# A change to a kernel

A Trainium2 kernel in raw Bass. Each change is traced through the code before it is run; then its result is given, and at the end why.

## The inputs

The reference program's inputs, by name, type and shape:

~~~text
dense_ctx: float32 [1024, 16]
ids: int32 [1024, 39]
tbl_0: float32 [125000, 16]
tbl_1: float32 [1000, 16]
tbl_2: float32 [1250, 16]
tbl_3: float32 [1000, 16]
tbl_4: float32 [1000, 16]
tbl_5: float32 [1000, 16]
tbl_6: float32 [125000, 16]
tbl_7: float32 [1000, 16]
tbl_8: float32 [125000, 16]
tbl_9: float32 [1250, 16]
tbl_10: float32 [12500, 16]
tbl_11: float32 [1000, 16]
tbl_12: float32 [12500, 16]
tbl_13: float32 [125000, 16]
tbl_14: float32 [125000, 16]
tbl_15: float32 [1250, 16]
tbl_16: float32 [1000, 16]
tbl_17: float32 [12500, 16]
tbl_18: float32 [1250, 16]
tbl_19: float32 [12500, 16]
tbl_20: float32 [12500, 16]
tbl_21: float32 [1000, 16]
tbl_22: float32 [1000, 16]
tbl_23: float32 [1250, 16]
tbl_24: float32 [1000, 16]
tbl_25: float32 [1000, 16]
tbl_26: float32 [1000, 16]
tbl_27: float32 [1000, 16]
tbl_28: float32 [1000, 16]
tbl_29: float32 [12500, 16]
tbl_30: float32 [125000, 16]
tbl_31: float32 [1000, 16]
tbl_32: float32 [125000, 16]
tbl_33: float32 [125000, 16]
tbl_34: float32 [1000, 16]
tbl_35: float32 [12500, 16]
tbl_36: float32 [1250, 16]
tbl_37: float32 [125000, 16]
tbl_38: float32 [125000, 16]
W_top1: float32 [272, 512]
b_top1: float32 [512]
W_top2: float32 [512, 256]
b_top2: float32 [256]
W_top3: float32 [256, 1]
L0_rec_w0: float32 [39, 39, 128]
L0_rec_w1: float32 [39, 64, 128]
L0_rec_w2: float32 [39, 64, 128]
L0_rec_b0: float32 [128]
L0_rec_b1: float32 [128]
L0_rec_b2: float32 [128]
~~~

## The kernel

This version passes the check below. Parts that the changes do not touch are left out, as marked.

~~~python
from contextlib import ExitStack
import concourse.bass as bass
from concourse import mybir
P = 128
F32 = mybir.dt.float32
F32R = mybir.dt.float32r
I32 = mybir.dt.int32
ALU = mybir.AluOpType
ACT = mybir.ActivationFunctionType
AX = mybir.AxisListType
BATCH, FIELDS, DIM = 1024, 39, 16
SIZE = 128
HALF = SIZE // 2
DENSE, TOP1, TOP2 = 16, 512, 256
BT = 32
COLS = BT * DIM
TILES = BATCH // BT
QUAD = P // BT
PADDED = 40
FETCHES = PADDED // QUAD
FETCH_SLOTS = 4
DELTAS = PADDED // 2 + 1
REP0 = 3
ROWS0 = REP0 * PADDED
CH0 = DELTAS // REP0
SAVED_ROWS = PADDED + PADDED // 2
FIELD_PARTS = ((0, 32), (32, 8))
R, C = 8, 16
NI = PADDED // R
NJ = HALF // C
WIDTH = NJ
GROUPS = (2, NI, NI)
GROUP_LIST = [(layer, g) for layer in range(3) for g in range(GROUPS[layer])]
KIND = (("W", "W"), ("P", "V", "P", "W", "V"), ("P", "P", "V", "W", "P"))
SPLIT_OF = [[g for g in range(GROUPS[layer]) if KIND[layer][g] != "W"] for layer in range(3)]
WHOLE_OF = [[g for g in range(GROUPS[layer]) if KIND[layer][g] == "W"] for layer in range(3)]
KEPT = [(0, 0), (1, 0), (0, 1), (1, 2), (1, 3), (2, 0), (2, 1), (2, 3), (2, 4)]
BY_POOL = [(layer, g) for layer, g in GROUP_LIST if KIND[layer][g] == "P"]
BY_VECTOR = [(layer, g) for layer, g in GROUP_LIST if KIND[layer][g] == "V"]
RING = 4
HALVES = 2
WIDE = WIDTH // HALVES
PARTS = 2
BANKS = 3
TOP_N = 256
TOP_TILES = TOP_N // BT
TOPS = BATCH // TOP_N
def chunks_of(layer, g):
    return range(WIDTH * g, min(WIDTH * g + WIDTH, CH0 if layer == 0 else NI * NJ))
def there(s, layer):
    return 0 <= s - layer < TILES
def by_last(s, layer, g):
    return (s, layer, g) == (TILES + 1, 2, 4)
def in_turn(members, slots):
    slot, held, order = {}, {}, []
    for s in range(TILES + 2):
        for layer, g in members:
            if there(s, layer):
                slot[s, layer, g] = len(order) % slots
                held[s, layer, g] = order[-slots] if len(order) >= slots else None
                order.append((s, layer, g))
    return slot, held
PROD_SLOT, PROD_HELD = in_turn(KEPT, RING)
PART_SLOT, PART_HELD = in_turn(BY_POOL, PARTS)
HALF_HELD = in_turn(BY_VECTOR, 1)[1]
PRODUCTS = ((0, 0, 0), (1, 2, 2), (0, 1, 0), (0, 0, 1), (0, 1, 1), (0, 1, 2), (0, 1, 3), (0, 1, 1), (0, 2, 0),
            (0, 1, 4), (0, 2, 1), (0, 1, 4), (0, 2, 3), (0, 2, 2), (0, 2, 4))
PRODUCTS_LAST = (((1, 2, 2), (0, 1, 0), (0, 1, 1), (0, 1, 2), (0, 1, 3), (0, 1, 1), (0, 2, 0), (0, 1, 4), (0, 1, 4),
                  (0, 2, 1), (0, 2, 3), (0, 2, 2), (0, 2, 4), (0, 2, 2)),
                 ((0, 2, 0), (0, 2, 1), (0, 2, 3), (0, 2, 2), (0, 2, 4), (0, 2, 2)))
def left_factors():
    uses = [(s - back, layer, g if layer else 0) for s in range(TILES + 2)
            for back, layer, g in (PRODUCTS if s < TILES else PRODUCTS_LAST[s - TILES]) if there(s - back, layer)]
    last = {at: n for n, at in enumerate(uses)}
    number, bank, held, holding = {}, {}, {}, [None] * BANKS
    for at in uses:
        if at not in number:
            k = min(range(BANKS), key=lambda m: -1 if holding[m] is None else last[holding[m]])
            number[at], bank[at], held[at] = len(number), k, holding[k]
            holding[k] = at
    return number, bank, held
SLICE_NUMBER, SLICE_BANK, SLICE_HELD = left_factors()
def top_piece(s):
    b, piece = divmod(s - 3, TOP_TILES)
    return (b - 1, piece) if b >= 1 and piece < 4 and s < TILES else (None, None)
def count(at):
    return at[0] - at[1] + 1
def count_half(at, half):
    return HALVES * (at[0] - at[1]) + half + 1
def build(nc, table, ids, bases, w0a, w0b, w1, w2, w1s, w2s, biases, dense_t, wt1, wt1d, wt2, wt3, out):
    ctx = ExitStack()
    with ctx:
        def sb(name, shape, dt=F32):
            return ctx.enter_context(nc.sbuf_tensor(name, shape, dt))
        def pb(name, shape):
            return ctx.enter_context(nc.psum_tensor(name, shape, F32))
        def sem(name):
            return ctx.enter_context(nc.semaphore(name))
        n_split = [WIDTH * len(SPLIT_OF[layer]) for layer in range(3)]
        w0_sb = sb("w0_sb", [ROWS0, CH0, SIZE])
        w_sb = [None] + [sb(f"w{layer}_sb", [P, NI * NJ - n_split[layer], SIZE]) for layer in (1, 2)]
        w_hi = [None] + [sb(f"w{layer}_hi", [P, n_split[layer], SIZE], F32R) for layer in (1, 2)]
        w_lo = [None] + [sb(f"w{layer}_lo", [P, n_split[layer], SIZE], F32R) for layer in (1, 2)]
# ... lines 104 to 110 left out
        gathered = sb("gathered", [P, FETCH_SLOTS, FETCHES, DIM])
        x0_left = sb("x0_left", [ROWS0, COLS])
        x0_rot = sb("x0_rot", [ROWS0, CH0, COLS])
        x0_spread = sb("x0_spread", [P, 2, NI, COLS])
# ... lines 115 to 117 left out
        prod = sb("prod", [P, RING, WIDTH, COLS])
        hi = sb("hi", [P, PARTS, WIDTH, COLS], F32R)
        lo = sb("lo", [P, PARTS, WIDTH, COLS], F32R)
        half_hi = sb("half_hi", [P, HALVES, WIDE, COLS], F32R)
        half_lo = sb("half_lo", [P, HALVES, WIDE, COLS], F32R)
        def staged(layer):
            flat = prod[:, 1 + layer].rearrange("p c n -> p (c n)")
            return flat[:, 0:n_split[layer] * SIZE].rearrange("p (c n) -> p c n", n=SIZE)
        w0b_sb = x2_spread[:].rearrange("p j n -> p (j n)")[0:ROWS0, 0:CH0 * SIZE].rearrange(
            "p (c n) -> p c n", n=SIZE)
        direct = sb("direct", [P, 3, COLS])
        direct2 = sb("direct2", [P, 2, COLS])
        base_sb = direct2[:, 0, 0:TILES * FETCHES].bitcast(I32)
        pooled = sb("pooled", [P, 2, 2, TOP_N])
        h1 = sb("h1", [P, TOP1 // P, TOP_N])
        h2 = h1[:, 0:TOP2 // P, :]
        y = h1[0:1, TOP1 // P - 1, :]
        z = [pb(f"z{layer}", [SIZE, COLS]) for layer in range(3)]
        top_ps = z[0][:].rearrange("p (m n) -> p m n", n=TOP_N)
        half_prod = pb("half_prod", [P, WIDE, COLS])
        x0_slice = pb("x0_slice", [P, BANKS, COLS])
        ids_landed = sem("ids_landed")
        ids_ready = sem("ids_ready")
        w0_landed = sem("w0_landed")
        w0_summed = sem("w0_summed")
        stage_landed = sem("stage_landed")
        hi_weights = sem("hi_weights")
        lo_weights = sem("lo_weights")
        w_landed = sem("w_landed")
# ... lines 147 to 149 left out
        rows_gathered = [sem(f"rows_gathered{k}") for k in range(FETCH_SLOTS)]
        x0_saved = [sem(f"x0_saved{k}") for k in range(2)]
        left_landed = sem("left_landed")
        rot_landed = [sem(f"rot{g}_landed") for g in range(GROUPS[0])]
        slice_landed = [[sem(f"slice{i}_landed{k}") for i in range(NI)] for k in range(2)]
# ... lines 155 to 158 left out
        slice_made = sem("slice_made")
        made = {at: sem(f"made{at[0]}{at[1]}") for at in KEPT}
        used = {at: sem(f"used{at[0]}{at[1]}") for at in KEPT}
# ... lines 162 to 171 left out
        left_z = [sem(f"left_z{layer}") for layer in range(3)]
# ... lines 173 to 181 left out
        y_done = sem("y_done")
        y_ready = sem("y_ready")
        out_written = sem("out_written")
        x0_dram = nc.dram_tensor("x0_dram", (TILES, SAVED_ROWS, COLS), F32, kind="Internal")
        x1_dram = nc.dram_tensor("x1_dram", (TILES, HALF, COLS), F32, kind="Internal")
        x2_dram = nc.dram_tensor("x2_dram", (TILES, HALF, COLS), F32, kind="Internal")
        block = ctx.enter_context(nc.Block())
        @block.sync
        def _(sp):
            def save_x0(t):
                slot = t % FETCH_SLOTS
                sp.wait_ge(rows_gathered[slot], 16 * FETCHES * (t // FETCH_SLOTS + 1))
                for first, n in ((0, FETCHES), (PADDED, FETCHES // 2)):
                    dst = bass.AP(x0_dram, (t * SAVED_ROWS + first) * COLS,
                                  [[DIM, P], [QUAD * COLS, n], [1, DIM]])
                    sp.dma_start(dst, gathered[:, slot, 0:n, :]).then_inc(x0_saved[t % 2], 16)
            def rotate_x0(t):
                sp.wait_ge(x0_saved[t % 2], 32 * (t // 2 + 1))
                for g in range(GROUPS[0]):
                    if t > 0:
                        sp.wait_ge(made[0, g], t)
                    c0, n = chunks_of(0, g)[0], len(chunks_of(0, g))
                    for h, m in FIELD_PARTS:
                        rows = slice(h * REP0, (h + m) * REP0)
                        if g == 0:
                            src = bass.AP(x0_dram, (t * SAVED_ROWS + h) * COLS, [[COLS, m], [0, REP0], [1, COLS]])
                            sp.dma_start(x0_left[rows, :], src).then_inc(left_landed, 16)
                        src = bass.AP(x0_dram, (t * SAVED_ROWS + h + c0) * COLS,
                                      [[COLS, m], [CH0 * COLS, REP0], [1, n * COLS]])
                        sp.dma_start(x0_rot[rows, c0:c0 + n, :].rearrange("p c n -> p (c n)"), src).then_inc(
                            rot_landed[g], 16)
            def spread_x0(t, slices):
                for i in slices:
                    if t >= 2:
                        sp.wait_ge(slice_made, SLICE_NUMBER[t, 2, i] + 1)
                    src = bass.AP(x0_dram, (t * SAVED_ROWS + i) * COLS, [[0, C], [NI * COLS, R], [1, COLS]])
                    sp.dma_start(x0_spread[:, t % 2, i, :], src).then_inc(slice_landed[t % 2][i], 16)
            def spread_x1(t):
                if t > 0:
                    sp.wait_ge(half_made[1, 4], HALVES * t)
                sp.wait_ge(x1_saved, 16 * (t + 1))
                src = bass.AP(x1_dram, t * HALF * COLS, [[NJ * COLS, C], [0, R], [1, NJ * COLS]])
                sp.dma_start(x1_spread[:].rearrange("p j n -> p (j n)"), src).then_inc(x1_landed, 16)
            def spread_x2(t):
                last = t == TILES - 1
                if last:
                    sp.wait_ge(half_made[1, 4], HALVES * TILES)
                elif t > 0:
                    sp.wait_ge(half_made[2, 2], HALVES * t)
                sp.wait_ge(x2_saved, 16 * (t + 1))
                src = bass.AP(x2_dram, t * HALF * COLS, [[NJ * COLS, C], [0, R], [1, NJ * COLS]])
                dst = x1_spread if last else x2_spread
                sp.dma_start(dst[:].rearrange("p j n -> p (j n)"), src).then_inc(x2_landed, 16)
            sp.dma_start(idx[:], ids).then_inc(ids_landed, 16)
            sp.dma_start(base_sb, bases).then_inc(ids_landed, 16)
            sp.dma_start(w0_sb[:], w0a).then_inc(w0_landed, 16)
            sp.dma_start(w0b_sb, w0b).then_inc(w0_landed, 16)
            save_x0(0)
            rotate_x0(0)
            save_x0(1)
            for s in range(TILES + 2):
                if s + 1 < TILES:
                    rotate_x0(s + 1)
                if s < TILES:
                    spread_x0(s, (0, 1))
                    spread_x1(s)
                if s + 2 < TILES:
                    save_x0(s + 2)
                if s < TILES:
                    spread_x0(s, (2, 3, 4))
                if 0 <= s - 1 < TILES:
                    spread_x2(s - 1)
# ... lines 254 to 260 left out
        def _(pool):
            def fetch(t, which):
                if t >= TILES:
                    return
                slot = t % FETCH_SLOTS
                if t >= FETCH_SLOTS and which[0] == 0:
                    pool.wait_ge(x0_saved[t % 2], 32 * ((t - FETCH_SLOTS) // 2 + 1))
                for k in which:
                    pool.indirect_dma_start(gathered[:, slot, k, :], None, table,
                                            bass.IndirectOffsetOnAxis(idx[:, t * FETCHES + k:t * FETCHES + k + 1], 0)
                                            ).then_inc(rows_gathered[slot], 16)
            def lo_part(s, layer, g):
                if there(s, layer) and not by_last(s, layer, g):
                    at = (s, layer, g)
                    slot, held = PART_SLOT[at], PART_HELD[at]
                    if held is not None:
                        pool.wait_ge(used[held[1:]], count(held))
                    pool.wait_ge(hi_made[layer, g], count(at))
                    nc.gpsimd.tensor_tensor(lo[:, slot], prod[:, PROD_SLOT[at]], hi[:, slot],
                                            ALU.subtract).then_inc(lo_made[layer, g], 1)
            pool.wait_ge(ids_ready, 1)
            for t in range(3):
                fetch(t, range(FETCHES))
            for s in range(TILES + 2):
                lo_part(s, 1, 0)
                fetch(s + 3, range(0, 2))
                lo_part(s, 1, 2)
                fetch(s + 3, range(2, 4))
                lo_part(s, 2, 0)
                fetch(s + 3, range(4, 6))
                lo_part(s, 2, 1)
                fetch(s + 3, range(6, 8))
                lo_part(s, 2, 4)
                fetch(s + 3, range(8, 10))
        @block.tensor
        def _(pe):
            def begin(s, layer):
                if s > layer:
                    pe.wait_ge(left_z[layer], s - layer)
                b, piece = top_piece(s - 1) if layer == 0 else (None, None)
                if piece == 0:
                    pe.wait_ge(h1_ready, 4 * b + 2)
                elif piece == 1:
                    pe.wait_ge(h1_ready, 4 * (b + 1))
                elif piece == 2:
                    pe.wait_ge(h2_ready, 2 * (b + 1))
                elif piece == 3:
                    pe.wait_ge(y_ready, b + 1)
            def whole(s, layer, g, start=False, stop=False):
                if there(s, layer):
                    if start:
                        begin(s, layer)
                    rows, chunks, slot = ROWS0 if layer == 0 else P, chunks_of(layer, g), PROD_SLOT[s, layer, g]
                    pe.wait_ge(made[layer, g], s - layer + 1)
                    for c in chunks:
                        k = c % WIDTH
                        w = w0_sb[:, c, :] if layer == 0 else w_sb[layer][:, WHOLE_OF[layer].index(g) * WIDTH + k, :]
                        mm = nc.tensor.matmul(z[layer][:], w, prod[0:rows, slot, k, :],
                                              start=(start and k == 0), stop=(stop and c == chunks[-1]))
                    mm.then_inc(used[layer, g], 1)
            def high(s, layer, g, start=False):
                if there(s, layer):
                    if start:
                        begin(s, layer)
                    slot = PART_SLOT[s, layer, g]
                    pe.wait_ge(hi_made[layer, g], s - layer + 1)
                    for k in range(WIDTH):
                        n = SPLIT_OF[layer].index(g) * WIDTH + k
                        nc.tensor.matmul(z[layer][:], w_lo[layer][:, n, :], hi[:, slot, k, :],
                                         start=(start and k == 0), stop=False)
                        mm = nc.tensor.matmul(z[layer][:], w_hi[layer][:, n, :], hi[:, slot, k, :],
                                              start=False, stop=False)
                    mm.then_inc(high_used[layer, g], 1)
            def low(s, layer, g, stop=False):
                if there(s, layer):
                    slot = PART_SLOT[s, layer, g]
                    if by_last(s, layer, g):
                        pe.wait_ge(last_lo_made, 1)
                    else:
                        pe.wait_ge(lo_made[layer, g], s - layer + 1)
                    for k in range(WIDTH):
                        n = SPLIT_OF[layer].index(g) * WIDTH + k
                        mm = nc.tensor.matmul(z[layer][:], w_hi[layer][:, n, :], lo[:, slot, k, :],
                                              start=False, stop=(stop and k == WIDTH - 1))
                    mm.then_inc(used[layer, g], 1)
            def half_high(s, layer, g, half):
                if there(s, layer):
                    pe.wait_ge(half_hi_made[layer, g], count_half((s, layer), half))
                    for k in range(WIDE):
                        n = SPLIT_OF[layer].index(g) * WIDTH + half * WIDE + k
                        nc.tensor.matmul(z[layer][:], w_lo[layer][:, n, :], half_hi[:, half, k, :],
                                         start=False, stop=False)
                        mm = nc.tensor.matmul(z[layer][:], w_hi[layer][:, n, :], half_hi[:, half, k, :],
                                              start=False, stop=False)
                    mm.then_inc(half_high_used[layer, g], 1)
            def half_low(s, layer, g, half, stop=False):
                if there(s, layer):
                    pe.wait_ge(half_lo_made[layer, g], count_half((s, layer), half))
                    for k in range(WIDE):
                        n = SPLIT_OF[layer].index(g) * WIDTH + half * WIDE + k
                        mm = nc.tensor.matmul(z[layer][:], w_hi[layer][:, n, :], half_lo[:, half, k, :],
                                              start=False, stop=(stop and k == WIDE - 1))
                    mm.then_inc(half_low_used[layer, g], 1)
            def top1(b, half):
                if half == 0:
                    pe.wait_ge(direct_summed, TOP_TILES * (b + 1))
                    pe.wait_ge(direct2_summed, TOP_TILES * (b + 1))
                    pe.wait_ge(dense_landed[b % 2], 16 * (b // 2 + 1))
                else:
                    pe.wait_ge(h1_ready, 4 * b + 2)
                pe.wait_ge(left_z[0], min(TOP_TILES * (b + 1) + 4 + half, TILES))
                for k in range(2):
                    cols = slice((2 * half + k) * P, (2 * half + k + 1) * P)
                    for q in range(2):
                        nc.tensor.matmul(top_ps[:, k, :], wt1_sb[:, q, cols], pooled[:, b % 2, q, :],
                                         start=(q == 0), stop=False)
                    mm = nc.tensor.matmul(top_ps[:, k, :], wt1d_sb[:, cols], dense_sb[:, b % 2, :],
                                          start=False, stop=True)
                mm.then_inc(h1_done, 1)
            def top2(b):
                pe.wait_ge(h1_ready, 4 * (b + 1))
                pe.wait_ge(left_z[0], min(TOP_TILES * (b + 1) + 6, TILES))
                for m in range(TOP2 // P):
                    for k in range(TOP1 // P):
                        mm = nc.tensor.matmul(top_ps[:, m, :], wt2_sb[:, k, m * P:(m + 1) * P], h1[:, k, :],
                                              start=(k == 0), stop=(k == TOP1 // P - 1))
                mm.then_inc(h2_done, 1)
            def top3(b):
                pe.wait_ge(h2_ready, 2 * (b + 1))
                pe.wait_ge(left_z[0], min(TOP_TILES * (b + 1) + 7, TILES))
                for k in range(TOP2 // P):
                    mm = nc.tensor.matmul(top_ps[0:1, 0, :], wt3_sb[:, k:k + 1], h2[:, k, :],
                                          start=(k == 0), stop=(k == TOP2 // P - 1))
                mm.then_inc(y_done, 1)
# ... lines 395 to 425 left out
            def last_top3(b):
                for k in range(TOP2 // P):
                    if k == 0:
                        pe.wait_ge(h2_ready, 2 * b + 1)
                    else:
                        pe.wait_ge(last_ready, 3)
                    mm = nc.tensor.matmul(z[0][0:1, 0:TOP_N], wt3_sb[:, k:k + 1], h2[:, k, :],
                                          start=(k == 0), stop=(k == TOP2 // P - 1))
                mm.then_inc(y_done, 1)
            pe.wait_ge(w0_summed, 1)
            pe.wait_ge(lo_weights, 2)
            pe.wait_ge(w_landed, 32)
            pe.wait_ge(top_landed, 64)
            for s in range(TILES):
# ... lines 440 to 520 left out
        def _(dve):
            def factors(s, layer, g, chunks):
                if layer == 0:
                    dve.wait_ge(rot_landed[g], 16 * len(FIELD_PARTS) * (s + 1))
                    rows, right = ROWS0, x0_rot[:, chunks[0]:chunks[-1] + 1, :]
                else:
                    dve.wait_ge((x1_landed, x2_landed)[layer - 1], 16 * (s - layer + 1))
                    j = chunks[0] % NJ
                    spread = x1_spread if layer == 1 or s == TILES + 1 else x2_spread
                    rows, right = P, spread[:, j:j + len(chunks), :]
                at = (s, layer, g if layer else 0)
                dve.wait_ge(slice_made, SLICE_NUMBER[at] + 1)
                bank = SLICE_BANK[at]
                return x0_slice[0:rows, bank:bank + 1, :].to_broadcast([rows, len(chunks), COLS]), right
            def product(s, layer, g):
                if there(s, layer):
                    held, chunks, slot = PROD_HELD[s, layer, g], chunks_of(layer, g), PROD_SLOT[s, layer, g]
                    if held is not None:
                        dve.wait_ge((lo_made if held[1:] in BY_POOL else used)[held[1:]], count(held))
                    left, right = factors(s, layer, g, chunks)
                    nc.vector.tensor_tensor(prod[0:ROWS0 if layer == 0 else P, slot, 0:len(chunks), :],
                                            left, right, ALU.mult).then_inc(made[layer, g], 1)
            def half_product(s, layer, g, half):
                if there(s, layer):
                    held = (s, layer, g) if half else HALF_HELD[s, layer, g]
                    if held is not None:
                        dve.wait_ge(half_lo_made[held[1:]], count_half(held, 1 - half))
                    left, right = factors(s, layer, g, chunks_of(layer, g)[half * WIDE:(half + 1) * WIDE])
                    nc.vector.tensor_tensor(half_prod[:], left, right, ALU.mult).then_inc(half_made[layer, g], 1)
            def half_lo_part(s, layer, g, half):
                if there(s, layer):
                    held = HALF_HELD[s, layer, g]
                    if held is not None:
                        dve.wait_ge(half_low_used[held[1:]], count_half(held, half))
                    dve.wait_ge(half_hi_made[layer, g], count_half((s, layer), half))
                    nc.vector.tensor_tensor(half_lo[:, half], half_prod[:], half_hi[:, half],
                                            ALU.subtract).then_inc(half_lo_made[layer, g], 1)
            def last_lo_part(s, layer, g):
                at = (s, layer, g)
                slot, held = PART_SLOT[at], PART_HELD[at]
                dve.wait_ge(used[held[1:]], count(held))
                dve.wait_ge(hi_made[layer, g], count(at))
                nc.vector.tensor_tensor(lo[:, slot], prod[:, PROD_SLOT[at]], hi[:, slot],
                                        ALU.subtract).then_inc(last_lo_made, 1)
# ... lines 565 to 574 left out
            def sum_direct2(t):
                if not 0 <= t < TILES:
                    return
                b, k = divmod(t, TOP_TILES)
                dve.wait_ge(left_z[2], t + 1)
                nc.vector.tensor_reduce(pooled[:, b % 2, 1, k * BT:(k + 1) * BT],
                                        direct2[:, t % 2, :].rearrange("p (b d) -> p b d", d=DIM),
                                        AX.X, ALU.add).then_inc(direct2_summed, 1)
            dve.wait_ge(ids_landed, 32)
            nc.vector.tensor_tensor(idx[:], idx[:], base_sb, ALU.add).then_inc(ids_ready, 1)
            dve.wait_ge(w0_landed, 32)
            nc.vector.tensor_tensor(w0_sb[:], w0_sb[:], w0b_sb, ALU.add).then_inc(w0_summed, 1)
            for layer in (1, 2):
                dve.wait_ge(hi_weights, layer)
                nc.vector.tensor_tensor(w_lo[layer][:], staged(layer), w_hi[layer][:],
                                        ALU.subtract).then_inc(lo_weights, 1)
            dve.wait_ge(lo_weights, 2)
            for s in range(TILES):
                product(s, 0, 0)
                half_product(s - 1, 2, 2, 1)
# ... lines 595 to 652 left out
            def relu(dst, src, col):
                nc.vector.tensor_scalar(dst, src, bias_sb[:, col:col + 1], 0.0, ALU.add, ALU.max).then_inc(last_ready, 1)
# ... lines 655 to 662 left out
        def _(act):
            def take_slice(s, layer, g):
                if there(s, layer):
                    at, t = (s, layer, g), s - layer
                    bank, held = SLICE_BANK[at], SLICE_HELD[at]
                    if layer == 0:
                        act.wait_ge(left_landed, 16 * len(FIELD_PARTS) * (t + 1))
                    else:
                        act.wait_ge(slice_landed[t % 2][g], 16 * (t // 2 + 1))
                    if held is not None:
                        if held[1:] in BY_VECTOR:
                            act.wait_ge(half_made[held[1:]], count_half(held, HALVES - 1))
                        else:
                            act.wait_ge(made[0, 1] if held[1] == 0 else made[held[1:]], count(held))
                    if layer == 0:
                        nc.scalar.copy(x0_slice[0:ROWS0, bank, :], x0_left[:]).then_inc(slice_made, 1)
                    else:
                        nc.scalar.copy(x0_slice[:, bank, :], x0_spread[:, t % 2, g, :]).then_inc(slice_made, 1)
            def hi_part(s, layer, g):
                if there(s, layer):
                    at = (s, layer, g)
                    slot, held = PART_SLOT[at], PART_HELD[at]
                    act.wait_ge(made[layer, g], count(at))
                    if held is not None:
                        act.wait_ge(high_used[held[1:]], count(held))
                        act.wait_ge(lo_made[held[1:]], count(held))
                    nc.scalar.copy(hi[:, slot], prod[:, PROD_SLOT[at]]).then_inc(hi_made[layer, g], 1)
            def half_hi_part(s, layer, g, half):
                if there(s, layer):
                    held = HALF_HELD[s, layer, g]
                    act.wait_ge(half_made[layer, g], count_half((s, layer), half))
                    if held is not None:
                        act.wait_ge(half_high_used[held[1:]], count_half(held, half))
                    nc.scalar.copy(half_hi[:, half], half_prod[:]).then_inc(half_hi_made[layer, g], 1)
            def leave(s, layer):
# ... lines 698 to 701 left out
                if layer == 2:
                    if t < TILES - 1:
                        act.wait_ge(used[2, 4], t + 1)
                    else:
                        act.wait_ge(half_low_used[2, 2], HALVES * TILES)
                    if t >= 2:
                        act.wait_ge(direct2_summed, t - 1)
                    nc.scalar.activation(direct2[:, t % 2, :], zl[:], ACT.Relu, bias=b).then_inc(left_z[2], 1)
                    return
                if layer == 0:
                    act.wait_ge(used[0, 1], t + 1)
                else:
                    act.wait_ge(half_low_used[1, 4], HALVES * (t + 1))
# ... lines 715 to 726 left out
            def relu_top(src, dst, done, count, ready, col):
                act.wait_ge(done, count)
                for k in range(2):
                    nc.scalar.activation(dst[:, k, :], src[:, k, :], ACT.Relu,
                                         bias=bias_sb[:, col + k:col + k + 1]).then_inc(ready, 1)
            def relu_top1(b, half):
                if b > 0 and half == 1:
                    act.wait_ge(out_written, 16 * b)
                relu_top(top_ps, h1[:, 2 * half:2 * half + 2, :], h1_done, 2 * b + half + 1, h1_ready, 3 + 2 * half)
            def relu_top2(b):
                relu_top(top_ps, h2, h2_done, b + 1, h2_ready, 3 + TOP1 // P)
            def give_y(b):
                act.wait_ge(y_done, b + 1)
                nc.scalar.copy(y, top_ps[0:1, 0, :]).then_inc(y_ready, 1)
                act.wait_ge(y_ready, b + 1)
                act.dma_start(out[b * TOP_N:(b + 1) * TOP_N].rearrange("b o -> o b"), y).then_inc(out_written, 16)
            act.wait_ge(ids_landed, 32)
            act.dma_start(staged(1), w1s).then_inc(stage_landed, 16)
            act.dma_start(staged(2), w2s).then_inc(stage_landed, 16)
            act.dma_start(bias_sb[:], biases).then_inc(bias_landed, 16)
            act.dma_start(w_sb[1][:], w1).then_inc(w_landed, 16)
            act.dma_start(w_sb[2][:], w2).then_inc(w_landed, 16)
            for dst, src in ((wt1_sb, wt1), (wt1d_sb, wt1d), (wt2_sb, wt2), (wt3_sb, wt3)):
                act.dma_start(dst[:], src).then_inc(top_landed, 16)
            for b in range(2):
                act.dma_start(dense_sb[:, b, :], dense_t[:, b * TOP_N:(b + 1) * TOP_N]).then_inc(dense_landed[b], 16)
            act.wait_ge(stage_landed, 32)
            for layer in (1, 2):
                nc.scalar.copy(w_hi[layer][:], staged(layer)).then_inc(hi_weights, 1)
            act.wait_ge(bias_landed, 16)
            take_slice(0, 0, 0)
            for s in range(TILES):
                b, piece = top_piece(s)
                half_hi_part(s - 1, 2, 2, 1)
# ... lines 761 to 839 left out
def kernel(**inputs):
# ... lines 841 to 845 left out
    first_row = np.cumsum([0] + [len(t) for t in tables])
    fields = np.concatenate([np.arange(FIELDS), np.zeros(PADDED - FIELDS, np.int64)])
    def by_fetch(v):
        return v.reshape(TILES, BT, FETCHES, QUAD).transpose(3, 1, 0, 2).reshape(P, TILES * FETCHES)
    ids = by_fetch(given["ids"][:, fields])
    bases = by_fetch(np.broadcast_to(first_row[fields].astype(given["ids"].dtype), (BATCH, PADDED)))
    w0 = given["L0_rec_w0"]
# ... lines 853 to 862 left out
    def spread_weights(w):
        padded = np.zeros((R * NI, HALF, SIZE), w.dtype)
        padded[:FIELDS] = w
        return padded.reshape(R, NI, C, NJ, SIZE).transpose(2, 0, 1, 3, 4).reshape(P, NI, NJ, SIZE)
    def pick(w, groups):
        return w[:, groups].reshape(P, len(groups) * NJ, SIZE)
    def swap(w, axis):
        return np.concatenate([w.take(range(HALF, SIZE), axis), w.take(range(HALF), axis)], axis)
    def columns(v):
        return v.reshape(-1, P).T
# ... lines 873 to 895 left out
    aps = {k: nc.dram_tensor(k, v.shape, mybir.dt.from_np(v.dtype), kind="ExternalInput").ap()
           for k, v in arrays.items()}
    out = nc.dram_tensor("out", (BATCH, 1), F32, kind="ExternalOutput").ap()
# ... lines 899 to 902 left out
~~~

## The check

Each version is built for the chip and then run in the instruction-level simulator with its race detector on. The run must end, and the outputs must be finite and agree with the reference within bounds. A version can fail by a data race, a semaphore race, a deadlock, NaN or inf, wrong values, a read of memory that it has not written, or a refusal by the build. The simulator fills memory that was never written with NaN and refuses most reads of bytes that still belong to an earlier tile. The race detector takes semaphore waits and drains, with what follows from them, as order. Queue order serves between TensorE's matmuls and transposes, except in the row-tile case below; on another engine it does not order a compute instruction's write after an earlier compute instruction's read, whatever the distance. It also counts as data races, when nothing orders them, two engines on one PSUM bank and 32-partition quadrant, reads included; two matmuls from different row tiles of one tiling mode into one bank and quadrant; and two Pool instructions in which different Q7 cores both read or both write the same 16 partitions, the cores being counted from each operand's start partition. A wait on an engine's compute instruction covers its earlier compute instructions. Most reads of SBUF or PSUM bytes last written under another tensor's name are refused, padding included.

## Change 1, to the kernel above

~~~diff
--- before.py
+++ after.py
@@ -25,6 +25,10 @@
 CH0 = DELTAS // REP0
 SAVED_ROWS = PADDED + PADDED // 2
 FIELD_PARTS = ((0, 32), (32, 8))
+FIRST_COLS = COLS // 2
+FIRST_FIELDS = 8
+FIRST_FETCHES = PADDED // FIRST_FIELDS
+FIRST_ROWS = PADDED + 3 * FIRST_FIELDS
 R, C = 8, 16
 NI = PADDED // R
 NJ = HALF // C
@@ -85,6 +89,8 @@
     return (b - 1, piece) if b >= 1 and piece < 4 and s < TILES else (None, None)
 def count(at):
     return at[0] - at[1] + 1
+def count_fetched(t):
+    return (t + FETCH_SLOTS - 1) // FETCH_SLOTS
 def count_half(at, half):
     return HALVES * (at[0] - at[1]) + half + 1
 def build(nc, table, ids, bases, w0a, w0b, w1, w2, w1s, w2s, biases, dense_t, wt1, wt1d, wt2, wt3, out):
@@ -132,15 +138,25 @@
         h1 = sb("h1", [P, TOP1 // P, TOP_N])
         h2 = h1[:, 0:TOP2 // P, :]
         y = h1[0:1, TOP1 // P - 1, :]
-        z = [pb(f"z{layer}", [SIZE, COLS]) for layer in range(3)]
-        top_ps = z[0][:].rearrange("p (m n) -> p m n", n=TOP_N)
+        z0 = pb("z0", [SIZE, COLS])
+        z12 = pb("z12", [SIZE, 2, COLS])
+        z = [z0[:], z12[:, 0, :], z12[:, 1, :]]
+        top_ps = z[0].rearrange("p (m n) -> p m n", n=TOP_N)
         half_prod = pb("half_prod", [P, WIDE, COLS])
+        pairs = [v[:].rearrange("p j n -> p (j n)") for v in (z12, half_prod)]
         x0_slice = pb("x0_slice", [P, BANKS, COLS])
         ids_landed = sem("ids_landed")
         ids_ready = sem("ids_ready")
         w0_landed = sem("w0_landed")
         w0_summed = sem("w0_summed")
-        stage_landed = sem("stage_landed")
+        stage_landed = [sem(f"stage{layer}_landed") for layer in (1, 2)]
+        weights_copied = sem("weights_copied")
+        first_gathered = [sem(f"first_gathered{h}") for h in range(2)]
+        first_saved = [sem(f"first_saved{h}") for h in range(2)]
+        first_left = [sem(f"first_left{h}") for h in range(2)]
+        first_rot = [sem(f"first_rot{h}") for h in range(2)]
+        first_slices = sem("first_slices")
+        first_taken = sem("first_taken")
         hi_weights = sem("hi_weights")
         lo_weights = sem("lo_weights")
         w_landed = sem("w_landed")
@@ -182,24 +198,49 @@
         y_done = sem("y_done")
         y_ready = sem("y_ready")
         out_written = sem("out_written")
+        x0_first = nc.dram_tensor("x0_first", (2, FIRST_ROWS, FIRST_COLS), F32, kind="Internal")
         x0_dram = nc.dram_tensor("x0_dram", (TILES, SAVED_ROWS, COLS), F32, kind="Internal")
         x1_dram = nc.dram_tensor("x1_dram", (TILES, HALF, COLS), F32, kind="Internal")
         x2_dram = nc.dram_tensor("x2_dram", (TILES, HALF, COLS), F32, kind="Internal")
         block = ctx.enter_context(nc.Block())
         @block.sync
         def _(sp):
+            def save_first(h):
+                sp.wait_ge(first_gathered[h], 16 * FIRST_FETCHES)
+                for first, n in ((0, FIRST_FETCHES), (PADDED, 3)):
+                    dst = bass.AP(x0_first, (h * FIRST_ROWS + first) * FIRST_COLS,
+                                  [[DIM, P], [FIRST_FIELDS * FIRST_COLS, n], [1, DIM]])
+                    src = gathered[:, 0, h * FIRST_FETCHES:h * FIRST_FETCHES + n, :]
+                    sp.dma_start(dst, src).then_inc(first_saved[h], 16)
+            def rotate_first(h):
+                sp.wait_ge(first_saved[h], 32)
+                for f, m in FIELD_PARTS:
+                    rows = slice(f * REP0, (f + m) * REP0)
+                    at = (h * FIRST_ROWS + f) * FIRST_COLS
+                    src = bass.AP(x0_first, at, [[FIRST_COLS, m], [0, REP0], [1, FIRST_COLS]])
+                    sp.dma_start(x0_left[rows, h * FIRST_COLS:(h + 1) * FIRST_COLS], src).then_inc(first_left[h], 16)
+                    src = bass.AP(x0_first, at, [[FIRST_COLS, m], [CH0 * FIRST_COLS, REP0], [1, CH0 * FIRST_COLS]])
+                    dst = x0_rot[rows].rearrange("p c n -> p (c n)")[:, h * CH0 * FIRST_COLS:(h + 1) * CH0 * FIRST_COLS]
+                    sp.dma_start(dst, src).then_inc(first_rot[h], 16)
+            def spread_first():
+                for h in range(2):
+                    src = bass.AP(x0_first, h * FIRST_ROWS * FIRST_COLS,
+                                  [[0, C], [NI * FIRST_COLS, R], [FIRST_COLS, NI], [1, FIRST_COLS]])
+                    sp.dma_start(x0_spread[:, 0, :, h * FIRST_COLS:(h + 1) * FIRST_COLS], src).then_inc(
+                        first_slices, 16)
             def save_x0(t):
                 slot = t % FETCH_SLOTS
-                sp.wait_ge(rows_gathered[slot], 16 * FETCHES * (t // FETCH_SLOTS + 1))
+                sp.wait_ge(rows_gathered[slot], 16 * FETCHES * count_fetched(t))
                 for first, n in ((0, FETCHES), (PADDED, FETCHES // 2)):
                     dst = bass.AP(x0_dram, (t * SAVED_ROWS + first) * COLS,
                                   [[DIM, P], [QUAD * COLS, n], [1, DIM]])
                     sp.dma_start(dst, gathered[:, slot, 0:n, :]).then_inc(x0_saved[t % 2], 16)
             def rotate_x0(t):
-                sp.wait_ge(x0_saved[t % 2], 32 * (t // 2 + 1))
+                sp.wait_ge(x0_saved[t % 2], 32 * ((t + 1) // 2))
+                if t == 1:
+                    sp.wait_ge(made[0, 1], 1)
                 for g in range(GROUPS[0]):
-                    if t > 0:
-                        sp.wait_ge(made[0, g], t)
+                    sp.wait_ge(made[0, g], t)
                     c0, n = chunks_of(0, g)[0], len(chunks_of(0, g))
                     for h, m in FIELD_PARTS:
                         rows = slice(h * REP0, (h + m) * REP0)
@@ -236,18 +277,21 @@
             sp.dma_start(base_sb, bases).then_inc(ids_landed, 16)
             sp.dma_start(w0_sb[:], w0a).then_inc(w0_landed, 16)
             sp.dma_start(w0b_sb, w0b).then_inc(w0_landed, 16)
-            save_x0(0)
-            rotate_x0(0)
+            for h in range(2):
+                save_first(h)
+                rotate_first(h)
+            spread_first()
             save_x0(1)
             for s in range(TILES + 2):
                 if s + 1 < TILES:
                     rotate_x0(s + 1)
+                if 0 < s < TILES:
+                    spread_x0(s, (0, 1))
                 if s < TILES:
-                    spread_x0(s, (0, 1))
                     spread_x1(s)
                 if s + 2 < TILES:
                     save_x0(s + 2)
-                if s < TILES:
+                if 0 < s < TILES:
                     spread_x0(s, (2, 3, 4))
                 if 0 <= s - 1 < TILES:
                     spread_x2(s - 1)
@@ -263,12 +307,15 @@
                 if t >= TILES:
                     return
                 slot = t % FETCH_SLOTS
-                if t >= FETCH_SLOTS and which[0] == 0:
-                    pool.wait_ge(x0_saved[t % 2], 32 * ((t - FETCH_SLOTS) // 2 + 1))
+                if t == FETCH_SLOTS and which[0] == 0:
+                    for h in range(2):
+                        pool.wait_ge(first_saved[h], 32)
+                elif t > FETCH_SLOTS and which[0] == 0:
+                    pool.wait_ge(x0_saved[t % 2], 32 * ((t - FETCH_SLOTS + 1) // 2))
                 for k in which:
                     pool.indirect_dma_start(gathered[:, slot, k, :], None, table,
                                             bass.IndirectOffsetOnAxis(idx[:, t * FETCHES + k:t * FETCHES + k + 1], 0)
-                                            ).then_inc(rows_gathered[slot], 16)
+                                            ).then_inc(rows_gathered[slot] if t else first_gathered[k // FIRST_FETCHES], 16)
             def lo_part(s, layer, g):
                 if there(s, layer) and not by_last(s, layer, g):
                     at = (s, layer, g)
@@ -307,7 +354,7 @@
                 elif piece == 3:
                     pe.wait_ge(y_ready, b + 1)
             def whole(s, layer, g, start=False, stop=False):
-                if there(s, layer):
+                if there(s, layer) and (s, layer) != (0, 0):
                     if start:
                         begin(s, layer)
                     rows, chunks, slot = ROWS0 if layer == 0 else P, chunks_of(layer, g), PROD_SLOT[s, layer, g]
@@ -315,7 +362,7 @@
                     for c in chunks:
                         k = c % WIDTH
                         w = w0_sb[:, c, :] if layer == 0 else w_sb[layer][:, WHOLE_OF[layer].index(g) * WIDTH + k, :]
-                        mm = nc.tensor.matmul(z[layer][:], w, prod[0:rows, slot, k, :],
+                        mm = nc.tensor.matmul(z[layer], w, prod[0:rows, slot, k, :],
                                               start=(start and k == 0), stop=(stop and c == chunks[-1]))
                     mm.then_inc(used[layer, g], 1)
             def high(s, layer, g, start=False):
@@ -326,9 +373,9 @@
                     pe.wait_ge(hi_made[layer, g], s - layer + 1)
                     for k in range(WIDTH):
                         n = SPLIT_OF[layer].index(g) * WIDTH + k
-                        nc.tensor.matmul(z[layer][:], w_lo[layer][:, n, :], hi[:, slot, k, :],
+                        nc.tensor.matmul(z[layer], w_lo[layer][:, n, :], hi[:, slot, k, :],
                                          start=(start and k == 0), stop=False)
-                        mm = nc.tensor.matmul(z[layer][:], w_hi[layer][:, n, :], hi[:, slot, k, :],
+                        mm = nc.tensor.matmul(z[layer], w_hi[layer][:, n, :], hi[:, slot, k, :],
                                               start=False, stop=False)
                     mm.then_inc(high_used[layer, g], 1)
             def low(s, layer, g, stop=False):
@@ -340,7 +387,7 @@
                         pe.wait_ge(lo_made[layer, g], s - layer + 1)
                     for k in range(WIDTH):
                         n = SPLIT_OF[layer].index(g) * WIDTH + k
-                        mm = nc.tensor.matmul(z[layer][:], w_hi[layer][:, n, :], lo[:, slot, k, :],
+                        mm = nc.tensor.matmul(z[layer], w_hi[layer][:, n, :], lo[:, slot, k, :],
                                               start=False, stop=(stop and k == WIDTH - 1))
                     mm.then_inc(used[layer, g], 1)
             def half_high(s, layer, g, half):
@@ -348,9 +395,9 @@
                     pe.wait_ge(half_hi_made[layer, g], count_half((s, layer), half))
                     for k in range(WIDE):
                         n = SPLIT_OF[layer].index(g) * WIDTH + half * WIDE + k
-                        nc.tensor.matmul(z[layer][:], w_lo[layer][:, n, :], half_hi[:, half, k, :],
+                        nc.tensor.matmul(z[layer], w_lo[layer][:, n, :], half_hi[:, half, k, :],
                                          start=False, stop=False)
-                        mm = nc.tensor.matmul(z[layer][:], w_hi[layer][:, n, :], half_hi[:, half, k, :],
+                        mm = nc.tensor.matmul(z[layer], w_hi[layer][:, n, :], half_hi[:, half, k, :],
                                               start=False, stop=False)
                     mm.then_inc(half_high_used[layer, g], 1)
             def half_low(s, layer, g, half, stop=False):
@@ -358,7 +405,7 @@
                     pe.wait_ge(half_lo_made[layer, g], count_half((s, layer), half))
                     for k in range(WIDE):
                         n = SPLIT_OF[layer].index(g) * WIDTH + half * WIDE + k
-                        mm = nc.tensor.matmul(z[layer][:], w_hi[layer][:, n, :], half_lo[:, half, k, :],
+                        mm = nc.tensor.matmul(z[layer], w_hi[layer][:, n, :], half_lo[:, half, k, :],
                                               start=False, stop=(stop and k == WIDE - 1))
                     mm.then_inc(half_low_used[layer, g], 1)
             def top1(b, half):
@@ -432,8 +479,17 @@
                     mm = nc.tensor.matmul(z[0][0:1, 0:TOP_N], wt3_sb[:, k:k + 1], h2[:, k, :],
                                           start=(k == 0), stop=(k == TOP2 // P - 1))
                 mm.then_inc(y_done, 1)
+            def first_whole(h):
+                pe.wait_ge(made[0, h], 1)
+                flat = prod[0:ROWS0, PROD_SLOT[0, 0, h]].rearrange("p c n -> p (c n)")
+                for c in range(CH0):
+                    mm = nc.tensor.matmul(z[0][:, h * FIRST_COLS:(h + 1) * FIRST_COLS], w0_sb[:, c, :],
+                                          flat[:, c * FIRST_COLS:(c + 1) * FIRST_COLS], start=(c == 0), stop=(c == CH0 - 1))
+                mm.then_inc(used[0, h], 1)
             pe.wait_ge(w0_summed, 1)
-            pe.wait_ge(lo_weights, 2)
+            for h in range(2):
+                first_whole(h)
+            pe.wait_ge(lo_weights, 4)
             pe.wait_ge(w_landed, 32)
             pe.wait_ge(top_landed, 64)
             for s in range(TILES):
@@ -521,7 +577,7 @@
         def _(dve):
             def factors(s, layer, g, chunks):
                 if layer == 0:
-                    dve.wait_ge(rot_landed[g], 16 * len(FIELD_PARTS) * (s + 1))
+                    dve.wait_ge(rot_landed[g], 16 * len(FIELD_PARTS) * s)
                     rows, right = ROWS0, x0_rot[:, chunks[0]:chunks[-1] + 1, :]
                 else:
                     dve.wait_ge((x1_landed, x2_landed)[layer - 1], 16 * (s - layer + 1))
@@ -532,8 +588,29 @@
                 dve.wait_ge(slice_made, SLICE_NUMBER[at] + 1)
                 bank = SLICE_BANK[at]
                 return x0_slice[0:rows, bank:bank + 1, :].to_broadcast([rows, len(chunks), COLS]), right
+            def first_product(h):
+                dve.wait_ge(first_rot[h], 16 * len(FIELD_PARTS))
+                if h == 0:
+                    dve.wait_ge(first_taken, 1)
+                else:
+                    dve.wait_ge(slice_made, SLICE_NUMBER[0, 0, 0] + 1)
+                bank, shape = SLICE_BANK[0, 0, 0], [ROWS0, CH0, FIRST_COLS]
+                left = x0_slice[0:ROWS0, bank:bank + 1, h * FIRST_COLS:(h + 1) * FIRST_COLS].to_broadcast(shape)
+                right = x0_rot[:].rearrange("p c n -> p (c n)")[:, h * CH0 * FIRST_COLS:(h + 1) * CH0 * FIRST_COLS]
+                out = prod[0:ROWS0, PROD_SLOT[0, 0, h]].rearrange("p c n -> p (c n)")[:, 0:CH0 * FIRST_COLS]
+                nc.vector.tensor_tensor(out.rearrange("p (c n) -> p c n", n=FIRST_COLS), left,
+                                        right.rearrange("p (c n) -> p c n", n=FIRST_COLS), ALU.mult
+                                        ).then_inc(made[0, h], 1)
+            def low_weights(layer, part):
+                dve.wait_ge(hi_weights, layer)
+                dve.wait_ge(weights_copied, 2 * layer + part)
+                n = n_split[layer] // 2
+                chunks = slice(part * n, (part + 1) * n)
+                nc.vector.tensor_tensor(w_lo[layer][:, chunks, :],
+                                        pairs[part][:, 0:n * SIZE].rearrange("p (c n) -> p c n", n=SIZE),
+                                        w_hi[layer][:, chunks, :], ALU.subtract).then_inc(lo_weights, 1)
             def product(s, layer, g):
-                if there(s, layer):
+                if there(s, layer) and (s, layer) != (0, 0):
                     held, chunks, slot = PROD_HELD[s, layer, g], chunks_of(layer, g), PROD_SLOT[s, layer, g]
                     if held is not None:
                         dve.wait_ge((lo_made if held[1:] in BY_POOL else used)[held[1:]], count(held))
@@ -582,13 +659,14 @@
                                         AX.X, ALU.add).then_inc(direct2_summed, 1)
             dve.wait_ge(ids_landed, 32)
             nc.vector.tensor_tensor(idx[:], idx[:], base_sb, ALU.add).then_inc(ids_ready, 1)
-            dve.wait_ge(w0_landed, 32)
-            nc.vector.tensor_tensor(w0_sb[:], w0_sb[:], w0b_sb, ALU.add).then_inc(w0_summed, 1)
+            dve.wait_ge(weights_copied, 1)
+            nc.vector.tensor_tensor(w0_sb[:], w0_sb[:], pairs[1][0:ROWS0, 0:CH0 * SIZE].rearrange(
+                "p (c n) -> p c n", n=SIZE), ALU.add).then_inc(w0_summed, 1)
             for layer in (1, 2):
-                dve.wait_ge(hi_weights, layer)
-                nc.vector.tensor_tensor(w_lo[layer][:], staged(layer), w_hi[layer][:],
-                                        ALU.subtract).then_inc(lo_weights, 1)
-            dve.wait_ge(lo_weights, 2)
+                for part in range(2):
+                    low_weights(layer, part)
+                first_product(layer - 1)
+            dve.wait_ge(lo_weights, 4)
             for s in range(TILES):
                 product(s, 0, 0)
                 half_product(s - 1, 2, 2, 1)
@@ -666,9 +744,11 @@
                     at, t = (s, layer, g), s - layer
                     bank, held = SLICE_BANK[at], SLICE_HELD[at]
                     if layer == 0:
-                        act.wait_ge(left_landed, 16 * len(FIELD_PARTS) * (t + 1))
+                        act.wait_ge(left_landed, 16 * len(FIELD_PARTS) * t)
+                    elif t == 0:
+                        act.wait_ge(first_slices, 32)
                     else:
-                        act.wait_ge(slice_landed[t % 2][g], 16 * (t // 2 + 1))
+                        act.wait_ge(slice_landed[t % 2][g], 16 * ((t + 1) // 2))
                     if held is not None:
                         if held[1:] in BY_VECTOR:
                             act.wait_ge(half_made[held[1:]], count_half(held, HALVES - 1))
@@ -678,6 +758,22 @@
                         nc.scalar.copy(x0_slice[0:ROWS0, bank, :], x0_left[:]).then_inc(slice_made, 1)
                     else:
                         nc.scalar.copy(x0_slice[:, bank, :], x0_spread[:, t % 2, g, :]).then_inc(slice_made, 1)
+            def take_first(h):
+                act.wait_ge(first_left[h], 16 * len(FIELD_PARTS))
+                cols = slice(h * FIRST_COLS, (h + 1) * FIRST_COLS)
+                nc.scalar.copy(x0_slice[0:ROWS0, SLICE_BANK[0, 0, 0], cols], x0_left[:, cols]
+                               ).then_inc(slice_made if h else first_taken, 1)
+            def split_weights(layer):
+                act.wait_ge(stage_landed[layer - 1], 16)
+                nc.scalar.copy(w_hi[layer][:], staged(layer)).then_inc(hi_weights, 1)
+                n = n_split[layer] // 2
+                for part in range(2):
+                    if layer == 2:
+                        act.wait_ge(lo_weights, part + 1)
+                    elif part == 1:
+                        act.wait_ge(w0_summed, 1)
+                    nc.scalar.copy(pairs[part][:, 0:n * SIZE], staged(layer)[:, part * n:(part + 1) * n, :].rearrange(
+                        "p c n -> p (c n)")).then_inc(weights_copied, 1)
             def hi_part(s, layer, g):
                 if there(s, layer):
                     at = (s, layer, g)
@@ -706,7 +802,7 @@
                         act.wait_ge(half_low_used[2, 2], HALVES * TILES)
                     if t >= 2:
                         act.wait_ge(direct2_summed, t - 1)
-                    nc.scalar.activation(direct2[:, t % 2, :], zl[:], ACT.Relu, bias=b).then_inc(left_z[2], 1)
+                    nc.scalar.activation(direct2[:, t % 2, :], zl, ACT.Relu, bias=b).then_inc(left_z[2], 1)
                     return
                 if layer == 0:
                     act.wait_ge(used[0, 1], t + 1)
@@ -741,8 +837,8 @@
                 act.wait_ge(y_ready, b + 1)
                 act.dma_start(out[b * TOP_N:(b + 1) * TOP_N].rearrange("b o -> o b"), y).then_inc(out_written, 16)
             act.wait_ge(ids_landed, 32)
-            act.dma_start(staged(1), w1s).then_inc(stage_landed, 16)
-            act.dma_start(staged(2), w2s).then_inc(stage_landed, 16)
+            act.dma_start(staged(1), w1s).then_inc(stage_landed[0], 16)
+            act.dma_start(staged(2), w2s).then_inc(stage_landed[1], 16)
             act.dma_start(bias_sb[:], biases).then_inc(bias_landed, 16)
             act.dma_start(w_sb[1][:], w1).then_inc(w_landed, 16)
             act.dma_start(w_sb[2][:], w2).then_inc(w_landed, 16)
@@ -750,11 +846,13 @@
                 act.dma_start(dst[:], src).then_inc(top_landed, 16)
             for b in range(2):
                 act.dma_start(dense_sb[:, b, :], dense_t[:, b * TOP_N:(b + 1) * TOP_N]).then_inc(dense_landed[b], 16)
-            act.wait_ge(stage_landed, 32)
+            act.wait_ge(w0_landed, 32)
+            nc.scalar.copy(pairs[1][0:ROWS0, 0:CH0 * SIZE], w0b_sb.rearrange("p c n -> p (c n)")).then_inc(
+                weights_copied, 1)
             for layer in (1, 2):
-                nc.scalar.copy(w_hi[layer][:], staged(layer)).then_inc(hi_weights, 1)
+                split_weights(layer)
+                take_first(layer - 1)
             act.wait_ge(bias_landed, 16)
-            take_slice(0, 0, 0)
             for s in range(TILES):
                 b, piece = top_piece(s)
                 half_hi_part(s - 1, 2, 2, 1)
@@ -846,7 +944,9 @@
     first_row = np.cumsum([0] + [len(t) for t in tables])
     fields = np.concatenate([np.arange(FIELDS), np.zeros(PADDED - FIELDS, np.int64)])
     def by_fetch(v):
-        return v.reshape(TILES, BT, FETCHES, QUAD).transpose(3, 1, 0, 2).reshape(P, TILES * FETCHES)
+        first = v[:BT].reshape(2, BT // 2, FIRST_FETCHES, FIRST_FIELDS).transpose(3, 1, 0, 2).reshape(P, FETCHES)
+        rest = v[BT:].reshape(TILES - 1, BT, FETCHES, QUAD).transpose(3, 1, 0, 2).reshape(P, (TILES - 1) * FETCHES)
+        return np.concatenate([first, rest], 1)
     ids = by_fetch(given["ids"][:, fields])
     bases = by_fetch(np.broadcast_to(first_row[fields].astype(given["ids"].dtype), (BATCH, PADDED)))
     w0 = given["L0_rec_w0"]
~~~

### Trace

1. Hunks in order.
 - Constants: FIRST_COLS 256, FIRST_FIELDS 8, FIRST_FETCHES 5, FIRST_ROWS 64. `count_fetched` is new.
 - PSUM: `z1` and `z2` become `z12`. `pairs` views `z12` and `half_prod` as 1024 fp32 each.
 - Semaphores: `stage_landed` is split in two; `weights_copied`, `first_*` and `first_taken` are added.
 - SP: `x0_first` in DRAM, with `save_first`, `rotate_first` and `spread_first`. Counts of `x0_saved`, `rows_gathered`, `made` and `slice_landed` are shifted by tile 0.
 - Pool: the fetch of tile 0 goes to `first_gathered`, and the guard for t = 4 changes.
 - PE: `whole` skips (0, 0), `first_whole` is added, `lo_weights` is awaited to 4, and `z` views are taken as APs.
 - DVE: `first_product` and `low_weights` are added, the w0 sum reads PSUM, and `product` skips (0, 0).
 - ACT: `take_first`, `split_weights` and the w0b copy are added; `take_slice(0, 0, 0)` is removed.
 - Host: `by_fetch` lays out tile 0 separately.

2. PSUM space. `z0` is 1 bank, `z12` 2, `half_prod` 2, `x0_slice` 3: total 8, as before. `pairs[part][:, 0:n * SIZE]` has n = 16 // 2 = 8, so 1024 columns, an exact fit. The w0b view needs 7 * 128 = 896. All ACT writes there are fp32, which PSUM accepts, and each DVE subtract or add has one PSUM input and one SBUF input, within the one-PSUM-input limit of the Trainium skill's PSUM page.

3. Host layout. `v[:32].reshape(2, 16, 5, 8).transpose(3, 1, 0, 2)` gives partition = field * 16 + sample and column = h * 5 + fetch. `save_first` writes at p * 16 = field * 256 + sample * 16, fetch step 8 * 256. Rows 0..39 are followed by fields 0..23 as rows 40..63. `rotate_first` reads at most row 39 + 14 + 6 = 59. In range and written.

4. Counts on SP. `save_x0(1)` awaits 160 * (4 // 4) = 160; t = 4 (slot 0, its first use of `rows_gathered[0]`) awaits 160 * (7 // 4) = 160; t = 5 awaits 320. `rotate_x0(1)` awaits `x0_saved[1]` at 32, t = 2 `x0_saved[0]` at 32, t = 31 32 * 16 = 512 from odd tiles 1..31, which are 16 saves. `slice_landed[0]` for t = 2 is 16 * (3 // 2) = 16. `rot_landed` for s = 1 is 32. These agree with the missing tile 0.

5. Reuse of `gathered`. Fetch t = 4 awaits both `first_saved` at 32 (two DMAs each). t = 5 awaits `x0_saved[1]` at 32 * 1, t = 6 `x0_saved[0]` at 32 (tile 2), t = 7 `x0_saved[1]` at 64 (tiles 1 and 3). Closed.

6. Could `rotate_x0(1)` overwrite `x0_left` or `x0_rot` early? It awaits `made[0, 1]` at 1. That comes from `first_product(1)`, which awaited `slice_made` 1 from `take_first(1)` and follows `first_product(0)` on DVE. A wait on an engine's compute instruction covers its earlier compute instructions. Closed.

7. Staging slots. `PROD_SLOT` is 0 for (0,0,0) and 1 for (0,0,1); `staged(1)` and `staged(2)` are slots 2 and 3. Product views take 7 * 256 = 1792 of 2048. `product(1, 0, 0)` writes slot 2 at s = 1; DVE has by then awaited `weights_copied` 5, so ACT's reads of both staged slots are done. `w0b_sb` is read by ACT before `weights_copied` 1, and DVE awaited that too.

8. Hand-over of `pairs`. `weights_copied` values: w0b 1, layer 1 parts 2 and 3, layer 2 parts 4 and 5. `dve.wait_ge(weights_copied, 2 * layer + part)` gives 2, 3, 4, 5. The layer 1 part 1 copy overwrites `pairs[1]` after `w0_summed` 1; the layer 2 copies await `lo_weights` 1 and 2. No cycle: DVE reaches `w0_summed` after count 1, and each later wait is on an earlier instruction of the other engine. DVE reading one pair while ACT fills the other touches disjoint banks.

9. PE. `first_whole(0)` and `(1)` write columns 0..255 and 256..511 of `z0`, each its own group with start at c = 0. The second start clears only written-bits; the first group is complete, so its data stays. `used[0, 0]` and `used[0, 1]` each reach 1, as `leave` awaits. The bias and exit lines of `leave` are partly left out.

10. `x0_slice`, the split left factor. Both halves use `SLICE_BANK[0, 0, 0]`, which is bank 0: every bank is free at the first use and `min` takes the first. `[P, BANKS, COLS]` fp32 makes one index exactly 2 KiB, so columns 0..255 and 256..511 share one PSUM bank. ACT writes `x0_slice[0:ROWS0, bank, cols]`, partitions 0..119; DVE reads `x0_slice[0:ROWS0, bank:bank + 1, ...]`, the same four quadrants.
 Question: what keeps `take_first(1)` on ACT apart from `first_product(0)` on DVE?

11. ACT in order: copy w0b, `split_weights(1)`, `take_first(0)` (increments `first_taken`), `split_weights(2)`, `take_first(1)`. Waits between `take_first(0)` and the write of `take_first(1)`: `stage_landed[1]` at 16, `lo_weights` at 1, `lo_weights` at 2, `first_left[1]` at 32.
 DVE in order: `low_weights(1, 0)` raises `lo_weights` to 1, `low_weights(1, 1)` to 2, then `first_product(0)` increments `made[0, 0]`, then `low_weights(2, 0)` raises it to 3.
 So `lo_weights` 2 is reached before `first_product(0)` in DVE's order and says nothing of its completion. No ACT wait before `take_first(1)` asks for `lo_weights` 3 or `made[0, 0]`.

12. Does an indirect path exist? `first_left[1]` is raised by SP DMAs in `rotate_first(1)`, which await only `first_saved[1]`, in turn `first_gathered[1]` from Pool after `ids_ready`. None of these depends on `made`. SP's first wait on `made` is in `rotate_x0(1)`, after both halves. In the other direction, `first_product(0)` awaits `first_rot[0]` and `first_taken` 1, which precede `take_first(1)` and do not order it. The read and the second write are therefore unordered.

13. The bytes are disjoint, but the Trainium skill's PSUM page says two engines on one bank and quadrant collide even at different addresses and asks for semaphores by bank × quadrant. `first_product(0)` is a 1792-element operation, so real overlap is plausible too, though on most timings the two ACT copies of layer 2 may separate them.

14. Remaining places. `take_first(1)` to `first_product(1)` is ordered by `slice_made` 1. `spread_first` follows both `first_saved` waits; its source rows r * 5 + i match, and `first_slices` 32 guards the reads. PE awaits `lo_weights` 4 before layer 1 writes `z12`. DVE awaits it before reusing `half_prod`. `last_top1` and `last_top2` are left out and are not judged.

15. Weighing: counts, layout and space close. The one fault is the unordered pair on `x0_slice` bank 0: the ACT write of half 1 against the DVE read of half 0. It is certain for a detector that goes by waits, since no chain joins them on any schedule, and it occurs in the prologue before any output. The forecast is a data race reported as a PSUM bank conflict.

Verdict before the run: it fails with a data race (chance of passing: 6 in 100).

### Result

The version failed with a data race.

~~~text
PsumBankConflict: PSUM bank conflict (core 0): Activation WRITE(x0_slice) and the earlier DVE READ(x0_slice) both use PSUM bank 5, partitions 0-31, and nothing orders them: the earlier instruction is DVE instruction #5 and engine Activation is only synchronized with DVE instructions through #4.
Prior Instruction I-7060 : DVE TensorTensor wait:S[first_taken]>=1 out=[dt.float32@prod_set:[[8192, 120], [1, 1792]]] in=[dt.float32@x0_slice_set:[[1536, 120], [0, 7], [1, 256]], dt.float32@x0_rot_set:[[3584, 120], [1, 1792]]] op=AluOpType.mult  update:S[made00]++1
Current Instruction I-9724 : ACT TensorCopy wait:S[first_left1]>=32 out=[dt.float32@x0_slice_set+256:[[1536, 120], [1, 256]]] in=[dt.float32@x0_left_set+256:[[512, 120], [1, 256]]]  update:S[slice_made]++1
~~~

## Trying a fix

Steps 11 to 13 found it: I-7060, DVE instruction #5, is `first_product(0)`; I-9724 is `take_first(1)` writing `x0_slice` in bank 5. `lo_weights` 2 covers DVE only through #4. The second copy must wait for `made[0, 0]` at 1.

~~~diff
--- before.py
+++ after.py
@@ -761,4 +761,6 @@
             def take_first(h):
                 act.wait_ge(first_left[h], 16 * len(FIELD_PARTS))
+                if h == 1:
+                    act.wait_ge(made[0, 0], 1)
                 cols = slice(h * FIRST_COLS, (h + 1) * FIRST_COLS)
                 nc.scalar.copy(x0_slice[0:ROWS0, SLICE_BANK[0, 0, 0], cols], x0_left[:, cols]
~~~

`made[0, 0]` reaches 1 when `first_product(0)` completes, so its bank read precedes the write. That product needs only `first_rot[0]`, `first_taken` and earlier weight copies, all ahead of `take_first(1)`, so no cycle arises. The next increment of `made[0, 0]` follows later `slice_made` counts. No space changes. The remaining risk is a second fault hidden behind this prologue stop, likely in left-out lines; the printed counts and reuses close. Chance of passing: 88 in 100.

The patched version passed the check.

The run confirms that one wait on `made[0, 0]` at 1 closes the race and that no printed or left-out line hid a second fault from this check; the patched version was not run on a chip. It cures the fault: the read now completes before the write. It gives up the overlap of the second half's copy with `first_product(0)`; the split into halves stays.

## Why change 1 failed

The deciding rule is in the check and on the Trainium skill's PSUM page: different engines must be ordered per bank and quadrant, even on disjoint columns.

A chip would be exposed too (not run): where the two overlap, that page gives `PSUM_COLLISION`, status 1004 and mostly wrong data for the reader. The kernel before the change filled the slice with one `take_slice(0, 0, 0)` before either product.

The trace in hindsight. The forecast was right, by the right cause. Steps 10 to 12 decided it.

Step 13 miscounts in "the two ACT copies of layer 2": `split_weights(2)` issues three copies between the two `take_first` calls. Its "on most timings" is unsupported, since no wait in that version fixes when `first_product(0)` ends against them.

Step 9 is not borne out in "each reach 1, as `leave` awaits": the printed wait for layer 0 is on `used[0, 1]` alone, which covers the earlier matmuls.

Step 1 is false in listing `made` among the counts shifted by tile 0: `sp.wait_ge(made[0, g], t)` keeps its count, and only a wait on `made[0, 1]` at 1 is added for t = 1. It also lists `slice_landed` under SP, while the wait whose count shifts is ACT's, in `take_slice`.

The patched version keeps the counts, layout and `pairs` hand-over of steps 2 to 9, and its pass settles those for the check, along with the omitted part of `leave` that step 9 set aside and the `last_top1` and `last_top2` of step 14.

To carry over. When one fill of a PSUM bank is split into column halves so that another engine can start on the first half, check that the second write waits for the first read or the first read for both writes, or give the halves different banks and guard the next reuse of the extra bank.
